# A change to a kernel

A Trainium2 kernel in Tile. Each change is traced through the code before it is run; then its result is given, and at the end why.

## The reference

~~~python
import numpy as np
import jax
import jax.numpy as jnp
def _softmax(x, axis=-1):
    return jax.nn.softmax(x, axis=axis)
def _gelu(x):
    return jax.nn.gelu(x, approximate=True)
def _silu(x):
    return jax.nn.silu(x)
def _sigmoid(x):
    return jax.nn.sigmoid(x)
def _layernorm(x, axis=-1, eps=1e-05):
    m = jnp.mean(x, axis=axis, keepdims=True)
    v = jnp.var(x, axis=axis, keepdims=True)
    return (x - m) / jnp.sqrt(v + eps)
def _scatter_add(tgt, idx, src, axis=0):
    return tgt.at[idx].add(src)
def _segment_sum(src, seg, n):
    return jax.ops.segment_sum(src, seg, n)
kernel_name = 'mk_cond_resid_d1_seqx_r2_c37050'
def setup_inputs(seed: int=0):
    np.random.seed(seed)
    _w = jnp.asarray
    def _rec_inputs():
        import jax
        import jax.numpy as jnp
        _rk = jax.random.key(seed)
        x = 7.22e-05 + 1 * jax.random.normal(jax.random.fold_in(_rk, 1), (8, 512, 1024), jnp.float32)
        _lenS = 512 - jax.random.randint(jax.random.fold_in(_rk, 7), (8,), 0, max(1, 512 // 4) + 1, jnp.int32)
        _lenS2 = 512 - jax.random.randint(jax.random.fold_in(_rk, 8), (8,), 0, max(1, 512 // 4) + 1, jnp.int32)
        cond_2048 = jax.random.bernoulli(jax.random.fold_in(_rk, 11), 0.5063, (8, 1024)).astype(jnp.float32)
        return (x, cond_2048)
    x, cond_2048 = _rec_inputs()
    def _L0_cond_setup():
        import jax, jax.numpy as jnp
        import numpy as np
        NH = 8
        NEG = -1e+30
        key = jax.random.key(seed)
        k1, k2, k3, k4 = jax.random.split(key, 4)
        B, D, T = (4, 512, 1024)
        x = jax.random.normal(k1, (B, D, T), dtype=jnp.float32)
        mask = jax.random.randint(k2, (B, T), 0, 2).astype(jnp.float32)
        lim = float(np.sqrt(6.0 / (D + D)))
        Wq = jax.random.uniform(k3, (D, D), dtype=jnp.float32, minval=-lim, maxval=lim)
        Wo = jax.random.uniform(k4, (D, D), dtype=jnp.float32, minval=-lim, maxval=lim)
        return {'x': x, 'mask': mask, 'Wq': Wq, 'Wo': Wo}
    _L0_cond_all = _L0_cond_setup()
    _L0_cond_in = {k: v for k, v in _L0_cond_all.items() if k in ('Wq', 'Wo')}
    del _L0_cond_all
    return {'x': x, 'cond_2048': cond_2048, 'L0_cond_Wq': _L0_cond_in['Wq'], 'L0_cond_Wo': _L0_cond_in['Wo']}
def reference(x, cond_2048, L0_cond_Wq, L0_cond_Wo):
    import jax
    import jax.numpy as jnp
    def _L0_cond_ref(x, mask, Wq, Wo):
        import jax, jax.numpy as jnp
        import numpy as np
        NH = 8
        NEG = -1e+30
        B, D, T = x.shape
        dk = D // NH
        scale = 1.0 / jnp.sqrt(jnp.asarray(dk, x.dtype))
        xt = jnp.transpose(x, (0, 2, 1))
        q = xt @ Wq.T
        qh = q.reshape(B, T, NH, dk).transpose(0, 2, 1, 3)
        scores = scale * jnp.einsum('bhqd,bhkd->bhqk', qh, qh)
        cmask = mask[:, None, None, :]
        rmask = mask[:, None, :, None]
        logits = (scores * cmask + (1.0 - cmask) * NEG) * rmask
        attn = jax.nn.softmax(logits, axis=-1)
        ctx = jnp.einsum('bhqk,bhkd->bhqd', attn, qh)
        ctx = ctx.transpose(0, 2, 1, 3).reshape(B, T, D)
        out = ctx @ Wo.T
        return jnp.transpose(out, (0, 2, 1))
    x = x + _L0_cond_ref(x, cond_2048, L0_cond_Wq, L0_cond_Wo)
    return x
_drawn_inputs = setup_inputs
def setup_inputs(seed=0):
    import zlib
    import numpy as np
    out = dict(_drawn_inputs(seed))
    spreads = {}
    factors = {}
    for name, (base, spread) in spreads.items():
        noise = np.random.default_rng([zlib.crc32(name.encode()), seed]).standard_normal(out[name].shape)
        drawn = base * np.exp(spread * noise) if base else spread * noise
        out[name] = jnp.asarray(drawn.astype(out[name].dtype))
    for name, factor in factors.items():
        out[name] = (out[name] * factor).astype(out[name].dtype)
    return out
~~~

## The kernel

This version passes the check below. Parts that the changes do not touch are left out, as marked.

~~~python
import math
from collections import deque
from contextlib import ExitStack
import concourse.bass as bass
import concourse.tile as tile
from concourse import mybir
from concourse.masks import make_identity
from concourse._compat import with_exitstack
F32 = mybir.dt.float32
I32 = mybir.dt.int32
AF = mybir.ActivationFunctionType
ALU = mybir.AluOpType
AX = mybir.AxisListType
PSUM = bass.MemoryType.PSUM
DRAM = bass.MemoryType.DRAM
NH = 8
NEG = -1e30
BIG = 3.0e38
Q = 32
NK = 576
TINY = 1e-26
@with_exitstack
def attention_of_all_tokens(ctx, tc, x, mask, out, ident, wqT, woT):
    nc = tc.nc
    B, D, T = x.shape
    P = 128
    DK = D // NH
    SCALE = 1.0 / math.sqrt(DK)
    ND = D // P
    NT = T // P
    NB = 512
# ... lines 32 to 34 left out
    sb = ctx.enter_context(tc.tile_pool(name="gsb", bufs=2))
    ps = ctx.enter_context(tc.tile_pool(name="gps", bufs=2, space=PSUM))
    dr = ctx.enter_context(tc.tile_pool(name="gdr", bufs=2, space=DRAM))
    def bank(name):
        return ps.tile([P, NB], F32, tag="t", name=name, bufs=4)
    xs, cqs, ncs, npens = {}, {}, {}, {}
    def load_batch(b):
        xs[b] = []
        for c in range(ND):
            xt = sb.tile([P, T], F32, tag="x", name=f"x_{b}_{c}", bufs=ND)
            nc.sync.dma_start(xt, x[b, c * P : (c + 1) * P, :])
            xs[b].append(xt)
    def load_mask(b):
        cq = sb.tile([P, NT], F32, tag="cq", name=f"cq_{b}")
        with nc.allow_non_contiguous_dma(reason="a column of the mask"):
# ... lines 50 to 62 left out
    def prep_tasks(b, pr):
        nm = f"{b}_{pr}"
        qT = sb.tile([P, T], F32, tag="qT", name=f"qT_{nm}", bufs=1)
        def project(n):
            cols = slice(n * NB, (n + 1) * NB)
            pq = bank(f"pq_{nm}_{n}")
# ... lines 69 to 79 left out
            for h in range(2):
                rows = slice(h * DK, (h + 1) * DK)
# ... lines 82 to 85 left out
                k2 = sb.tile([P, NB], F32, tag="k2", name=f"k2_{nm}_{h}", bufs=3)
                nc.gpsimd.tensor_tensor(k2, q2[:, 0:NB], ncs[b], ALU.mult)
                q2s[b, pr, h], k2s[b, pr, h] = q2, k2
        def values():
            v = sb.tile([P, T], F32, tag="v", name=f"v_{nm}", bufs=1)
            nc.vector.transpose(
                v.rearrange("p (j b) -> p b j", j=Q), qT.rearrange("p (b j) -> p b j", j=Q)
            )
            vds[b, pr] = dr.tile([P, T], F32, tag="vd", name=f"vd_{nm}", bufs=3)
# ... lines 95 to 97 left out
    def spread(b, pr, h):
        if (b, pr) not in vds:
            return
        v4 = sb.tile([P, DK, T // Q], F32, tag="v4", name=f"v4_{b}_{pr}_{h}", bufs=2)
        for a in range(A):
            nc.sync.dma_start(
                v4[a * Q : (a + 1) * Q, :, :].rearrange("i (d j) b -> i d (j b)", d=2),
                vds[b, pr][h * DK : (h + 1) * DK, :].rearrange("(d i) n -> i d n", i=Q),
            )
        v4s[b, pr, h] = v4
    es, rs, sums, ris, tes, rbs, cTs, avs = {}, {}, {}, {}, {}, {}, {}, {}
    def scores(u):
        b, pr, h, c = u
        nm = "%d_%d_%d_%d" % u
        q2, k2 = q2s[b, pr, h], k2s[b, pr, h]
        s = ps.tile([P, T], F32, tag="s", name=f"s_{nm}")
        for r in range(2):
            at = (c * P + r * NB) % T
            nc.tensor.matmul(
                s[:, r * NB : (r + 1) * NB],
                q2[r * DK : (r + 1) * DK, at : at + P],
                k2[r * DK : (r + 1) * DK, :],
# ... lines 120 to 122 left out
        if c == 0:
            sums[b, pr, h] = sb.tile([P, NT], F32, tag="sum", name=f"sum_{nm}")
            rs[b, pr, h] = sb.tile([P, T // Q, NT, Q], F32, tag="r", name=f"r_{nm}")
        e = sb.tile([P, T], F32, tag="e", name=f"e_{nm}", bufs=3)
        least = sb.tile([P, 1], F32, tag="least", name=f"least_{nm}", bufs=4)
        nc.vector.tensor_tensor_reduce(
            e, s, npens[b], cqs[b][:, c : c + 1], BIG, ALU.add, ALU.min, least
        )
        nc.scalar.activation(
            e, e, AF.Exp, bias=least, scale=-1.0, accum_out=sums[b, pr, h][:, c : c + 1]
        )
        es[u] = e
    def turn(u):
        b, pr, h, c = u
        nc.vector.transpose(
            rs[b, pr, h][:, :, c, :], es.pop(u).rearrange("p (b j) -> p b j", j=Q)
        )
    def invert(head):
        ris[head] = sb.tile([P, NT], F32, tag="ri", name="ri_%d_%d_%d" % head)
        nc.vector.reciprocal(ris[head], sums.pop(head))
    def shares(head):
        b, pr, h = head
        nm = "%d_%d_%d" % head
        ri = ris.pop(head)
        pt = bank(f"pr_{nm}")
        nc.tensor.transpose(pt[:NT, :P], ri, ident)
        rt = sb.tile([NT, P], F32, tag="rt", name=f"rt_{nm}")
        nc.scalar.copy(rt, pt[:NT, :P])
        row = dr.tile([NT, P], F32, tag="row", name=f"row_{nm}")
        nc.sync.dma_start(row, rt)
        if h == 0:
            rbs[b, pr] = sb.tile([P, T], F32, tag="rb", name=f"rb_{nm}", bufs=1)
        nc.sync.dma_start(
            rbs[b, pr][h * DK : (h + 1) * DK, :],
            row.rearrange("t p -> (t p)").partition_broadcast(DK),
        )
    def attend(head, part):
        b, pr, h = head
        nm = "%d_%d_%d" % head
        v4, r = v4s[head], rs[head]
        if part == 0:
            avs[head] = [bank(f"av_{nm}_{a}") for a in range(A)]
        av = avs[head]
        for g in range(part * A // 2, (part + 1) * A // 2):
            for t in range(NT):
                m = t % 2
                for a in range(A):
                    nc.tensor.matmul(
                        av[a][m * DK : (m + 1) * DK, 0 : NT * Q],
                        v4[a * Q : (a + 1) * Q, :, A * t + g],
                        r[a * Q : (a + 1) * Q, A * t + g, :, :].rearrange("p c j -> p (c j)"),
                        start=(g == 0 and t < 2),
                        stop=(g == A - 1 and t >= NT - 2),
# ... lines 176 to 178 left out
        rows = slice(h * DK, (h + 1) * DK)
        if h == 0:
            tes[b, pr] = [
                sb.tile([P, NT, A, Q], F32, tag=f"te{m}", name=f"te{m}_{nm}", bufs=1)
                for m in range(2)
            ]
            cTs[b, pr] = [
                sb.tile([P, NB], F32, tag="cT", name=f"cT_{nm}_{n}", bufs=10) for n in range(NN)
            ]
        te = tes[b, pr]
        for a in range(A):
            for m in range(2):
                nc.scalar.copy(
                    te[m][rows, :, a, :],
                    av[a][m * DK : (m + 1) * DK, 0 : NT * Q].rearrange("p (c j) -> p c j", j=Q),
# ... lines 194 to 196 left out
        for n in range(NN):
            cols = slice(n * NB, (n + 1) * NB)
            nc.gpsimd.tensor_tensor(
                flat[0][rows, cols], flat[0][rows, cols], flat[1][rows, cols], ALU.add
            )
            nc.gpsimd.tensor_tensor(
                cTs[b, pr][n][rows, :], flat[0][rows, cols], rbs[b, pr][rows, cols], ALU.mult
            )
        if h == 1 and pr == ND - 1:
            outs.extend(lambda ec=ec, n=n: output(b, ec, n) for n in range(NN) for ec in range(ND))
    def output(b, ec, n):
        nm = f"{b}_{ec}_{n}"
        cols = slice(n * NB, (n + 1) * NB)
        xr = sb.tile([P, NB], F32, tag="xr", name=f"xr_{nm}")
        nc.sync.dma_start(xr, x[b, ec * P : (ec + 1) * P, cols])
        po = bank(f"po_{nm}")
        for dc in range(ND):
            nc.tensor.matmul(
                po,
                woT[:, dc, ec * P : (ec + 1) * P],
                cTs[b, dc][n],
                start=(dc == 0),
                stop=(dc == ND - 1),
            )
        o = sb.tile([P, NB], F32, tag="o", name=f"o_{nm}")
        nc.scalar.copy(o, po)
        nc.gpsimd.tensor_tensor(o, o, xr, ALU.add)
        nc.gpsimd.dma_start(out[b, ec * P : (ec + 1) * P, cols], o)
    order = [(b, pr) for b in range(B) for pr in range(ND)]
    heads = [(b, pr, h) for b, pr in order for h in range(2)]
    preps, outs = deque(), deque()
    with tc.manual_schedule():
        load_batch(0)
# ... lines 230 to 232 left out
        for h in range(2):
            spread(*order[0], h)
        last = None
        for i in range(len(heads) + 1):
            head = heads[i] if i < len(heads) else None
            before = heads[i - 1] if i else None
            if head:
# ... lines 240 to 244 left out
                elif pr == ND - 2 and b + 1 < B:
                    load_batch(b + 1)
                    load_mask(b + 1)
            for s in range(NT // 2):
                for c in (2 * s, 2 * s + 1):
                    if head:
                        scores((*head, c))
                    if last:
                        turn(last)
                        if last[3] == NT - 1:
                            invert(last[:3])
                    last = (*head, c) if head else None
                if s in (1, 2) and before:
                    attend(before, s - 1)
                    if s == 2 and order.index(before[:2]) + 1 < len(order):
                        spread(*order[order.index(before[:2]) + 1], before[2])
                if s in (0, 3):
                    if preps:
                        preps.popleft()()
                    if outs and not (head and head[2] == 0):
                        outs.popleft()()
                if s == 0 and before:
# ... lines 267 to 274 stand in the diff
    DK = D // NH
    SCALE = 1.0 / math.sqrt(DK)
    ND = D // P
    NT = T // P
    NB = 512
    NN = T // NB
    G = NB // P
    A = P // Q
    KH = NK // 2
    sizes = [min(P, NK - c * P) for c in range(-(-NK // P))]
    NC = len(sizes)
    LAST = NC - 1
    assert sizes[LAST] == DK == P // 2
    W = NC * P
    sb = ctx.enter_context(tc.tile_pool(name="fsb", bufs=2))
    ps = ctx.enter_context(tc.tile_pool(name="fps", bufs=2, space=PSUM))
# ... lines 291 to 326 stand in the diff
            for d in range(ND):
                t = sb.tile([P, NB], F32, tag="x", name=f"x_{b}_{d}_{r}", bufs=NN * ND)
                nc.sync.dma_start(t, x[b, d * P : (d + 1) * P, r * NB : (r + 1) * NB])
                xs[b][d, r] = t
    def queries_of(b):
        valid = sb.tile([P, NK], F32, tag="valid", name=f"valid_{b}")
        nc.gpsimd.tensor_scalar(valid, count, kept[:, b : b + 1], None, ALU.is_lt)
        part = sb.tile([P, KH], F32, tag="part", name=f"part_{b}")
        for r in range(2):
# ... lines 336 to 342 stand in the diff
            nc.tensor.transpose(pt[:, d * P : (d + 1) * P], xs[b][d, r][:, at : at + P], ident)
# ... lines 344 to 368 stand in the diff
            xcs[b] = sb.tile([P, ND, NK], F32, tag="xc", name=f"xc_{b}", bufs=1)
        xin = xins[b][i]
        pt = bank(f"xc_{b}_{i}")
        for d in range(ND):
            nc.tensor.transpose(
                pt[:, d * n : (d + 1) * n], xin[:n, d * P : (d + 1) * P], ident[:n, :n]
            )
        nc.scalar.copy(
            xcs[b][:, :, i * P : i * P + n], pt[:, : ND * n].rearrange("p (d n) -> p d n", d=ND)
        )
        if i == LAST:
            mean = sb.tile([P, ND], F32, tag="mean", name=f"mean_{b}")
            nc.vector.tensor_tensor(mean, xbars[b][:, :, 0], xbars[b][:, :, 1], ALU.add)
            nc.vector.tensor_scalar(xcs[b][:, :, NK - 1], mean, 1.0 / T, None, ALU.mult)
    qTs, vs, tops, biases = {}, {}, {}, {}
    def project(pair, hf):
        b, pr = pair
        nm = f"{b}_{pr}"
        if hf == 0:
            qTs[pair] = sb.tile([P, W], F32, tag="qT", name=f"qT_{nm}", bufs=4)
        qT = qTs[pair]
        cols = slice(hf * KH, (hf + 1) * KH)
        pq = bank(f"pq_{nm}_{hf}")
        for d in range(ND):
            nc.tensor.matmul(
                pq[:, :KH],
                wqT[:, d, pr * P : (pr + 1) * P],
                xcs[b][:, d, cols],
                start=(d == 0),
                stop=(d == ND - 1),
# ... lines 399 to 405 stand in the diff
        v = sb.tile([P, NC, P], F32, tag="v", name=f"v_{nm}", bufs=4)
        for at, n in ((0, LAST), (LAST, 1)):
            pt = bank(f"v_{nm}_{at}")
            for i in range(n):
                c = at + i
                nc.tensor.transpose(
                    pt[:, i * P : (i + 1) * P], qT[:, c * P : (c + 1) * P], ident
                )
            nc.vector.tensor_copy(
                v[:, at : at + n, :], pt[:, : n * P].rearrange("p (c d) -> p c d", d=P)
# ... lines 416 to 422 stand in the diff
            sq.rearrange("p c (h d) -> p (c h) d", h=2),
            axis=AX.X,
            op=ALU.add,
# ... lines 426 to 443 stand in the diff
    def scores(pair, c):
        qT, nm = qTs[pair], "%d_%d_%d" % (*pair, c)
        heads = [slice(h * DK, (h + 1) * DK) for h in range(2)]
        keys = slice(c * P, c * P + sizes[c])
        if c < LAST:
            e = sb.tile([P, 2, 2, KH], F32, tag="e", name=f"e_{nm}", bufs=6)
        else:
            e = sb.tile([P, 1, 2, KH], F32, tag="el", name=f"el_{nm}")
            s = ps.tile([P, 2, NB], F32, tag="s", name=f"s_{nm}")
        for hf in range(2):
            queries = slice(hf * KH, (hf + 1) * KH)
            to = slice(0, P)
            if c < LAST:
                s = ps.tile([P, 2, NB], F32, tag="s", name=f"s_{nm}_{hf}")
            else:
                to = slice(hf * DK, (hf + 1) * DK)
            for h in range(2):
                nc.tensor.matmul(
                    s[to, h, :KH], qT[heads[h], keys], qT[heads[h], queries], start=True, stop=True
                )
            if c < LAST or hf == 1:
                nc.scalar.activation(
                    e[:, hf if c < LAST else 0, :, :],
                    s[:, :, :KH],
                    AF.Exp,
                    bias=biases[pair][:, c : c + 1],
                    scale=SCALE,
                )
        es[pair, c] = e
    def add_up(pair, c):
        b, pr = pair
# ... lines 475 to 481 stand in the diff
                e[:, :, h, :],
                (valid if c < LAST else part).rearrange("p (f k) -> p f k", k=KH),
                1.0,
                0.0,
                ALU.mult,
                ALU.add,
                sums[pr % 2][:, h, c : c + 1],
            )
    def attend(pair):
        nm = "%d_%d" % pair
        v = vs.pop(pair)
        av = ps.tile([P, 2, NB], F32, tag="av", name=f"av_{nm}", bufs=1)
        for c in range(NC):
            e = es[pair, c]
            for hf in range(2):
                for h in range(2):
                    head = slice(h * DK, (h + 1) * DK)
                    keys = slice(0, P) if c < LAST else slice(hf * DK, (hf + 1) * DK)
                    nc.tensor.matmul(
                        av[head, hf, :KH],
                        v[keys, c, head],
                        e[keys, hf if c < LAST else 0, h, :],
                        start=(c == 0),
                        stop=(c == LAST),
                    )
        avs[pair] = av
    def invert(pair):
        b, pr = pair
        acc, ri = sums[pr % 2], ris[pr % 2]
        pt = bank(f"half_{b}_{pr}")
        nc.tensor.matmul(pt[:, 0:2], halves, acc[:, :, LAST], start=True, stop=True)
        nc.vector.tensor_copy(acc[:, :, LAST], pt[:, 0:2])
        for h in range(2):
            nc.vector.tensor_tensor(acc[:, h, :], acc[:, h, :], pads[:, b, :], ALU.add)
        nc.vector.tensor_tensor(low, low, acc, ALU.min)
        nc.vector.tensor_scalar(acc, acc, TINY, None, ALU.max)
        nc.vector.reciprocal(ri[:, : 2 * NC], acc.rearrange("p h c -> p (h c)"))
        rt = sb.tile([P, Q], F32, tag="rt", name=f"rt_{b}_{pr}")
        nc.vector.transpose(rt, ri)
        row = dr.tile([2, NC, A, Q], F32, tag="row", name=f"row_{b}_{pr}")
        for a in range(A):
            nc.sync.dma_start(
                row[:, :, a, :].rearrange("h c j -> (h c) j"), rt[a * Q : a * Q + 2 * NC, :]
            )
        rb = sb.tile([P, W], F32, tag="rb", name=f"rb_{b}_{pr}")
        for h in range(2):
            nc.sync.dma_start(
                rb[h * DK : (h + 1) * DK, :],
                row[h].rearrange("c a j -> (c a j)").partition_broadcast(DK),
            )
        rbs[pair] = rb
    def contexts(pair):
        cT = sb.tile([P, NK], F32, tag="cT", name="cT_%d_%d" % pair, bufs=ND + 3)
        av, rb = avs.pop(pair), rbs.pop(pair)
        nc.vector.tensor_tensor(
            cT.rearrange("p (f k) -> p f k", f=2),
            av[:, :, :KH],
            rb[:, :NK].rearrange("p (f k) -> p f k", f=2),
            ALU.mult,
        )
# ... lines 542 to 548 stand in the diff
            ods[b] = dr.tile([NK, D], F32, tag="od", name=f"od_{b}")
        po = bank(f"po_{b}_{i}")
        for pr in range(ND):
            nc.tensor.matmul(
                po[:n, :],
                cTs[b, pr][:, i * P : i * P + n],
                woT[:, pr, :],
                start=(pr == 0),
                stop=(pr == ND - 1),
            )
        oc = sb.tile([P, D], F32, tag="oc", name=f"oc_{b}_{i}", bufs=4)
        nc.scalar.copy(oc[:n, :], po[:n, :])
        stores[0].append(
            lambda: nc.sync.dma_start(ods[b][i * P : i * P + n, :], oc[:n, :])
        )
    def load_rest(b):
        for r in range(NN):
            for d in range(ND):
                xr = sb.tile([P, NB], F32, tag="xr", name=f"xr_{b}_{r}_{d}", bufs=NN * ND)
                nc.sync.dma_start(xr, x[b, d * P : (d + 1) * P, r * NB : (r + 1) * NB])
                xrs[b, r, d] = xr
    def fetch(b):
        for i in range(NT):
            g = sb.tile([P, D], F32, tag="g", name=f"g_{b}_{i}", bufs=NT)
            nc.gpsimd.indirect_dma_start(
                out=g,
                out_offset=None,
                in_=ods[b],
                in_offset=bass.IndirectOffsetOnAxis(ap=origin[:, b, i : i + 1], axis=0),
            )
            gs[b, i] = g
    def finish(b, r, d):
        xr = xrs.pop((b, r, d))
        pt = bank(f"o_{b}_{r}_{d}")
        for i in range(G):
            nc.tensor.transpose(
                pt[:, i * P : (i + 1) * P], gs[b, r * G + i][:, d * P : (d + 1) * P], ident
            )
        nc.vector.tensor_tensor(xr, pt, xr, ALU.add)
        stores[0].append(
            lambda: nc.sync.dma_start(out[b, d * P : (d + 1) * P, r * NB : (r + 1) * NB], xr)
        )
    def issue_stores():
        for store in stores[1]:
            store()
        stores[1] = stores[0]
        stores[0] = []
# ... lines 596 to 602 stand in the diff
            front.append((0.6, lambda: values(ahead)))
# ... lines 604 to 610 stand in the diff
            if pr < 3:
                mine = {0: (0, 1), 1: (2, 3), 2: (4,)}[pr]
# ... lines 613 to 619 stand in the diff
        total = [max(0.1, sum(c for c, _ in x)) for x in lists]
        while lists[0] or lists[1]:
            k = 0 if lists[0] and (not lists[1] or t[0] / total[0] <= t[1] / total[1]) else 1
            cost, task = lists[k].popleft()
# ... lines 624 to 643 stand in the diff
            before = pairs[p - 1] if p else None
            todo = tasks_of(p)
            share = sum(t for t, _ in todo) / NC
            done = 0.0
            for c in range(NC):
                scores(pair, c)
                if c:
                    add_up(pair, c - 1)
                if c == 0 and before:
                    add_up(before, LAST)
# ... lines 654 to 670 stand in the diff
                    fetch(b - 1)
                while todo and (done < share * (c + 1) - 0.3 or c == LAST):
                    cost, task = todo.pop(0)
                    task()
                    done += cost
                issue_stores()
            attend(pair)
        last = pairs[-1]
        add_up(last, LAST)
        invert(last)
        issue_stores()
        load_rest(B - 1)
        worst = sb.tile([P, 1], F32, tag="worst", name="worst")
        nc.vector.tensor_reduce(worst, low.rearrange("p h c -> p (h c)"), axis=AX.X, op=ALU.min)
        pt = bank("worst_t")
        nc.tensor.transpose(pt[:1, :P], worst, ident)
        one = sb.tile([1, 1], F32, tag="one", name="one")
        nc.vector.tensor_reduce(one, pt[:1, :P], axis=AX.X, op=ALU.min)
        nc.vector.tensor_scalar(one, one, TINY, None, ALU.is_lt)
        nc.vector.tensor_copy(flag, one)
        contexts(last)
        for i in range(NC):
            output(B - 1, i)
            issue_stores()
        issue_stores()
        issue_stores()
        fetch(B - 1)
        for r in range(NN):
            for d in range(ND):
                finish(B - 1, r, d)
# ... lines 701 to 706 stand in the diff
    tc: tile.TileContext,
    x: bass.AP,
    mask: bass.AP,
    wq: bass.AP,
    wo: bass.AP,
    out: bass.AP,
):
    nc = tc.nc
# ... lines 715 to 811 stand in the diff
_INS = ['x', 'cond_2048', 'L0_cond_Wq', 'L0_cond_Wo']
_OUTS = [((8, 512, 1024), 'float32')]
def kernel(**inputs):
    import numpy as _np
    import concourse.bacc as _bacc
    import concourse.tile as _tile
    from concourse import mybir as _mybir
    from concourse.bass_utils import run_bass_kernel_spmd as _run
    nc = _bacc.Bacc("TRN2", target_bir_lowering=False, num_devices=1)
    arrays, args = {}, []
    for name in _INS:
        a = _np.ascontiguousarray(inputs[name])
        arrays[f"in_{name}_dram"] = a
        args.append(nc.dram_tensor(f"in_{name}_dram", a.shape, _mybir.dt.from_np(a.dtype), kind="ExternalInput").ap())
    for i, (shape, dtype) in enumerate(_OUTS):
        dt = _mybir.dt.from_np(_np.dtype(dtype))
        args.append(nc.dram_tensor(f"out_{i}_dram", shape, dt, kind="ExternalOutput").ap())
# ... lines 829 to 833 left out
~~~

## The check

Each version is built for the chip and then run in the instruction-level simulator with its race detector on. The run must end, and the outputs must be finite and agree with the reference within bounds. A version can fail by a data race, a semaphore race, a deadlock, NaN or inf, wrong values, a read of memory that it has not written, or a refusal by the build. The simulator fills memory that was never written with NaN and refuses most reads of bytes that still belong to an earlier tile. Tile gives a tile its slot at its first write; tiles of one tag take their slots in the order in which the code first writes them, while other ready work may be reordered; a deadlock over slots is found when the kernel is built.

## Change 1, to the kernel above

~~~diff
--- before.py
+++ after.py
@@ -267,8 +267,7 @@
                     shares(before)
         while outs:
             outs.popleft()()
-@with_exitstack
-def attention_of_kept_tokens(ctx, tc, x, out, ident, wqT, woT, kept, place, origin, flag):
+def attention_of_kept_tokens(ctx, tc, x, mask, wq, wo, out, ident, wqT, woT, verdict, flag):
     nc = tc.nc
     B, D, T = x.shape
     P = 128
@@ -291,36 +290,20 @@
     dr = ctx.enter_context(tc.tile_pool(name="fdr", bufs=2, space=DRAM))
     keep = ctx.enter_context(tc.tile_pool(name="keep", bufs=1))
     count = keep.tile([P, NK], F32, name="count")
-    nc.gpsimd.iota(
-        count, pattern=[[1, NK]], base=0, channel_multiplier=0, allow_small_or_imprecise_dtypes=True
-    )
     key = keep.tile([P, NC], F32, name="key")
-    nc.gpsimd.iota(
-        key, pattern=[[P, NC]], base=0, channel_multiplier=1, allow_small_or_imprecise_dtypes=True
-    )
-    nc.vector.tensor_scalar(key[DK:P, LAST:NC], key[DK:P, LAST:NC], float(-DK), None, ALU.add)
+    kept = keep.tile([P, B], F32, name="kept")
+    origin = keep.tile([P, B, NT], I32, name="origin")
     pads = keep.tile([P, B, NC], F32, name="pads")
-    for b in range(B):
-        nc.vector.tensor_scalar(pads[:, b, :], key, kept[:, b : b + 1], None, ALU.is_ge)
     pens = keep.tile([P, B, NC], F32, name="pens")
-    nc.vector.tensor_scalar(pens, pads, NEG, None, ALU.mult)
     halves = keep.tile([P, P], F32, name="halves")
-    for r in range(2):
-        rows = slice(r * DK, (r + 1) * DK)
-        for k in range(2):
-            nc.vector.tensor_copy(halves[rows, k * DK : (k + 1) * DK], ident[rows, rows])
-    nscale = keep.tile([1, P], F32, name="nscale")
-    nc.vector.memset(nscale, -SCALE)
     low = keep.tile([P, 2, NC], F32, name="low")
-    nc.vector.memset(low, 1.0)
-    sums, ris = [], []
-    for i in range(2):
-        sums.append(keep.tile([P, 2, NC], F32, name=f"sums_{i}"))
-        ris.append(keep.tile([P, Q], F32, name=f"ris_{i}"))
-        nc.gpsimd.memset(ris[i], 1.0)
+    sums = [keep.tile([P, 2, NC], F32, name=f"sums_{i}") for i in range(2)]
+    ris = [keep.tile([P, Q], F32, name=f"ris_{i}") for i in range(2)]
+    ranks = dr.tile([B * NT, P], F32, name="ranks", bufs=1)
     def bank(name):
         return ps.tile([P, NB], F32, tag="t", name=name)
-    xs, xbars, xds, xins, xcs, valids = {}, {}, {}, {}, {}, {}
+    xs, xbars, xds, xins, xcs, valids, searches = {}, {}, {}, {}, {}, {}, {}
+    stores = [[], []]
     def load_batch(b):
         xs[b] = {}
         for r in range(NN):
@@ -336,7 +319,7 @@
             rows = slice(r * DK, (r + 1) * DK)
             nc.gpsimd.tensor_copy(part[rows, :], valid[rows, r * KH : (r + 1) * KH])
         valids[b] = valid, part
-    def sort(b, i):
+    def turn(b, i):
         r, at = divmod(i * P, NB)
         pt = bank(f"xt_{b}_{i}")
         for d in range(ND):
@@ -344,25 +327,42 @@
         if i == 0:
             xds[b] = dr.tile([T, D], F32, tag="xd", name=f"xd_{b}")
             xbars[b] = sb.tile([P, ND, NN], F32, tag="xbar", name=f"xbar_{b}")
-        xt = sb.tile([P, D], F32, tag="xt", name=f"xt_{b}_{i}", bufs=4)
+        xt = sb.tile([P, D], F32, tag="xt", name=f"xt_{b}_{i}", bufs=5)
         nc.scalar.copy(xt, pt)
-        nc.gpsimd.indirect_dma_start(
-            out=xds[b],
-            out_offset=bass.IndirectOffsetOnAxis(ap=place[:, b, i : i + 1], axis=0),
-            in_=xt,
-            in_offset=None,
-        )
+        stores[0].append(lambda: nc.sync.dma_start(xds[b][i * P : (i + 1) * P, :], xt))
         if i % G == G - 1:
             for d in range(ND):
                 nc.vector.tensor_reduce(
                     xbars[b][:, d, r : r + 1], xs[b][d, r], axis=AX.X, op=ALU.add
                 )
-    def load_rows(b):
-        xins[b] = []
-        for i, n in enumerate(sizes):
-            xin = sb.tile([P, D], F32, tag="xin", name=f"xin_{b}_{i}", bufs=NC)
-            nc.sync.dma_start(xin[:n, :], xds[b][i * P : i * P + n, :])
-            xins[b].append(xin)
+    def load_ranks(b):
+        rank = sb.tile([P, T], F32, tag="rank", name=f"rank_{b}", bufs=1)
+        nc.sync.dma_start(
+            rank, ranks[b * NT : (b + 1) * NT, :].rearrange("c p -> (c p)").partition_broadcast(P)
+        )
+        found = sb.tile([P, NC], F32, tag="found", name=f"found_{b}")
+        source = sb.tile([P, NC], I32, tag="source", name=f"source_{b}")
+        searches[b] = rank, found, source
+    def search(b, i):
+        rank, found, source = searches[b]
+        junk = sb.tile([P, T], F32, tag="junk", name=f"junk_{b}_{i}", bufs=1)
+        col = slice(i, i + 1)
+        nc.vector.tensor_scalar(
+            junk, rank, key[:, col], 0.0, ALU.is_le, ALU.add, accum_out=found[:, col]
+        )
+        nc.vector.tensor_scalar(source[:, col], found[:, col], float(T - 1), None, ALU.min)
+    def gather(b, i):
+        n = sizes[i]
+        if i == 0:
+            xins[b] = []
+        xin = sb.tile([P, D], F32, tag="xin", name=f"xin_{b}_{i}", bufs=NC)
+        nc.gpsimd.indirect_dma_start(
+            out=xin[:n, :],
+            out_offset=None,
+            in_=xds[b],
+            in_offset=bass.IndirectOffsetOnAxis(ap=searches[b][2][:n, i : i + 1], axis=0),
+        )
+        xins[b].append(xin)
     def collect(b, i):
         n = sizes[i]
         if i == 0:
@@ -399,7 +399,7 @@
             )
         nc.scalar.copy(qT[:, cols], pq[:, :KH])
         if hf == 1:
-            nc.gpsimd.tensor_copy(qT[:, NK:W], qT[:, NK - DK : NK])
+            nc.scalar.copy(qT[:, NK:W], pq[:, KH - DK : KH])
     def values(pair):
         nm = "%d_%d" % pair
         qT = qTs[pair]
@@ -416,7 +416,7 @@
             )
         vs[pair] = v
         sq = sb.tile([P, NC, P], F32, tag="sq", name=f"sq_{nm}", bufs=1)
-        nc.gpsimd.tensor_tensor(sq, v, v, ALU.mult)
+        nc.vector.tensor_tensor(sq, v, v, ALU.mult)
         lengths = sb.tile([P, 2 * NC], F32, tag="len", name=f"len_{nm}")
         nc.vector.tensor_reduce(
             lengths,
@@ -426,18 +426,15 @@
         )
         tops[pair] = sb.tile([P, 1], F32, tag="top", name=f"top_{nm}")
         nc.vector.tensor_reduce(tops[pair], lengths, axis=AX.X, op=ALU.max)
-    def longest(pair):
-        nm = "%d_%d" % pair
-        pt = bank(f"top_{nm}")
-        nc.tensor.transpose(pt[:1, :P], tops[pair], ident)
-        tops[pair] = sb.tile([1, 1], F32, tag="top1", name=f"top1_{nm}")
-        nc.vector.tensor_reduce(tops[pair], pt[:1, :P], axis=AX.X, op=ALU.max)
     def bias_of(pair):
         b, pr = pair
-        pt = bank(f"bias_{b}_{pr}")
-        nc.tensor.matmul(pt[:, 0:1], nscale, tops.pop(pair), start=True, stop=True)
+        pt = bank(f"top_{b}_{pr}")
+        nc.tensor.matmul(
+            pt[:, :P], tops.pop(pair).to_broadcast([P, P]), ident, start=True, stop=True
+        )
         m = sb.tile([P, 1], F32, tag="m", name=f"m_{b}_{pr}")
-        nc.vector.tensor_copy(m, pt[:, 0:1])
+        nc.vector.tensor_reduce(m, pt[:, :P], axis=AX.X, op=ALU.max)
+        nc.vector.tensor_scalar(m, m, -SCALE, None, ALU.mult)
         biases[pair] = sb.tile([P, NC], F32, tag="bias", name=f"bias_{b}_{pr}")
         nc.vector.tensor_scalar(biases[pair], pens[:, b, :], m, None, ALU.add)
     es, avs, rbs, cTs = {}, {}, {}, {}
@@ -475,7 +472,7 @@
         valid, part = valids[b]
         e = es[pair, c]
         for h in range(2):
-            junk = sb.tile([P, NK], F32, tag="junk", name=f"junk_{b}_{pr}_{c}_{h}", bufs=1)
+            junk = sb.tile([P, T], F32, tag="junk", name=f"junk_{b}_{pr}_{c}_{h}", bufs=1)
             n = NK if c < LAST else KH
             nc.vector.tensor_tensor_reduce(
                 junk[:, :n].rearrange("p (f k) -> p f k", k=KH),
@@ -542,7 +539,6 @@
         nc.vector.tensor_copy(cT[:, NK - 1 : NK], qTs.pop(pair)[:, NK - 1 : NK])
         cTs[pair] = cT
     ods, gs, xrs = {}, {}, {}
-    stores = [[], []]
     def output(b, i):
         n = sizes[i]
         if i == 0:
@@ -596,7 +592,7 @@
     pairs = [(b, pr) for b in range(B) for pr in range(ND)]
     def tasks_of(p):
         b, pr = pairs[p]
-        front, back, end = [], [], []
+        first, front, back, end = [], [], [], []
         if p + 2 < len(pairs):
             ahead = pairs[p + 2]
             front = [(2.0, lambda hf=hf: project(ahead, hf)) for hf in range(2)]
@@ -604,7 +600,11 @@
         if b + 1 < B:
             if pr < 2:
                 mine = range(0, 5) if pr == 0 else range(5, NT)
-                back += [(0.5, lambda i=i: sort(b + 1, i)) for i in mine]
+                turns = [(0.5, lambda i=i: turn(b + 1, i)) for i in mine]
+                if pr == 0:
+                    back += turns
+                else:
+                    first = turns
             if pr == 2:
                 front = [(0.5, lambda i=i: collect(b + 1, i)) for i in range(NC)] + front
         if b > 0:
@@ -613,7 +613,7 @@
                 (back if pr else end).extend((3.6, lambda i=i: output(b - 1, i)) for i in mine)
             else:
                 back += [(0.5, lambda r=r, d=d: finish(b - 1, r, d)) for r in range(NN) for d in range(ND)]
-        return mix(front, back) + end
+        return first + mix(front, back) + end
     def mix(front, back):
         todo, t = [], [0.0, 0.0]
         lists = [deque(front), deque(back)]
@@ -624,20 +624,120 @@
             t[k] += cost
             todo.append((cost, task))
         return todo
-    with tc.manual_schedule():
+    def turn_weights(w, wT, nm):
+        for d in range(ND):
+            pt = bank(f"{nm}_t{d}")
+            for e in range(ND):
+                nc.tensor.transpose(
+                    pt[:, e * P : (e + 1) * P], w[e][:, d * P : (d + 1) * P], ident
+                )
+            nc.scalar.copy(wT[:, d, :], pt)
+    def early():
+        BC = B * NT
+        mrow = keep.tile([BC, P], F32, name="mrow")
+        nc.sync.dma_start(mrow, mask.rearrange("b (c p) -> (b c) p", p=P))
         load_batch(0)
+        ws = []
+        for w, nm in ((wq, "wq"), (wo, "wo")):
+            ws.append([])
+            for e in range(ND):
+                t = sb.tile([P, D], F32, tag="g", name=f"{nm}_{e}", bufs=NT)
+                nc.sync.dma_start(t, w[e * P : (e + 1) * P, :])
+                ws[-1].append(t)
+        make_identity(nc, ident)
+        ones = keep.tile([P, P], F32, name="ones")
+        nc.gpsimd.memset(ones, 1.0)
+        upto = keep.tile([P, P], F32, name="upto")
+        before = keep.tile([BC, B, NT], F32, name="before")
+        same = keep.tile([BC, B], F32, name="same")
+        def where(t, src, pattern, op, base, mult):
+            nc.gpsimd.affine_select(
+                t, src, pattern=pattern, compare_op=op, fill=0.0, base=base, channel_multiplier=mult
+            )
+        where(upto, ones, [[1, P]], ALU.is_ge, 0, -1)
+        where(same, ones[:BC, :B], [[-NT, B]], ALU.is_ge, 0, 1)
+        where(same, same, [[NT, B]], ALU.is_ge, NT - 1, -1)
+        nc.gpsimd.tensor_copy(before, same.unsqueeze(2).to_broadcast([BC, B, NT]))
+        where(before, before, [[NT, B], [1, NT]], ALU.is_gt, 0, -1)
+        nc.gpsimd.iota(
+            key, pattern=[[P, NC]], base=0, channel_multiplier=1, allow_small_or_imprecise_dtypes=True
+        )
+        nc.gpsimd.iota(
+            count,
+            pattern=[[1, NK]],
+            base=0,
+            channel_multiplier=0,
+            allow_small_or_imprecise_dtypes=True,
+        )
+        for ri in ris:
+            nc.gpsimd.memset(ri, 1.0)
+        totals = keep.tile([BC, 2], F32, name="totals")
+        spread = keep.tile([BC, 2, P], F32, name="spread")
+        odd = keep.tile([BC, P], F32, name="odd")
+        nc.vector.tensor_reduce(totals[:, 0:1], mrow, axis=AX.X, op=ALU.add)
+        nc.vector.tensor_tensor(odd, mrow, mrow, ALU.mult)
+        nc.vector.tensor_tensor(odd, odd, mrow, ALU.not_equal)
+        nc.vector.tensor_reduce(totals[:, 1:2], odd, axis=AX.X, op=ALU.add)
+        nc.vector.tensor_copy(spread, totals.unsqueeze(2).to_broadcast([BC, 2, P]))
+        pt = bank("mcol_t")
+        nc.tensor.transpose(pt[:, :BC], mrow, ident[:BC, :BC])
+        mcol = keep.tile([P, BC], F32, name="mcol")
+        nc.scalar.copy(mcol, pt[:, :BC])
+        pr = bank("rank_t")
+        nc.tensor.matmul(pr[:BC, :P], mcol, upto, start=True, stop=False)
+        nc.tensor.matmul(
+            pr[:BC, :P], before.rearrange("p b c -> p (b c)"), spread[:, 0, :], start=False, stop=True
+        )
+        pk = bank("kept_t")
+        nc.tensor.matmul(pk[:, 0:B], spread[:, 0, :], same, start=True, stop=True)
+        nc.tensor.matmul(pk[:, B : B + 1], spread[:, 1, :], ones[:BC, 0:1], start=True, stop=True)
+        rank = keep.tile([BC, P], F32, name="rank_row")
+        nc.scalar.copy(rank, pr[:BC, :P])
+        nc.sync.dma_start(ranks, rank)
+        load_ranks(0)
+        nc.vector.tensor_scalar(key[DK:P, LAST:NC], key[DK:P, LAST:NC], float(-DK), None, ALU.add)
+        nc.vector.tensor_copy(kept, pk[:, 0:B])
+        most = keep.tile([P, 2], F32, name="most")
+        nc.vector.tensor_scalar(most[:, 1:2], pk[:, B : B + 1], float(T), None, ALU.mult)
+        nc.vector.tensor_reduce(most[:, 0:1], kept, axis=AX.X, op=ALU.max)
+        nc.vector.tensor_tensor(most[:, 0:1], most[:, 0:1], most[:, 1:2], ALU.add)
+        nc.vector.tensor_scalar(verdict, most[:, 0:1], float(2 * T), None, ALU.min)
+        home = keep.tile([BC, P], F32, name="home")
+        nc.vector.tensor_scalar(home, rank, float(-NK), None, ALU.add)
+        nc.vector.tensor_tensor(home, home, mrow, ALU.mult)
+        nc.vector.tensor_scalar(home, home, float(NK - 1), None, ALU.add)
+        nc.vector.memset(low, 1.0)
+        nc.vector.memset(flag, 1)
+        for r in range(2):
+            rows = slice(r * DK, (r + 1) * DK)
+            for k in range(2):
+                nc.vector.tensor_copy(halves[rows, k * DK : (k + 1) * DK], ident[rows, rows])
+        for b in range(B):
+            nc.vector.tensor_scalar(pads[:, b, :], key, kept[:, b : b + 1], None, ALU.is_ge)
+        nc.vector.tensor_scalar(pens, pads, NEG, None, ALU.mult)
+        for i in range(NT):
+            turn(0, i)
+            issue_stores()
+        issue_stores()
+        for i in range(NC):
+            search(0, i)
+        pt = bank("home_t")
+        nc.tensor.transpose(pt[:, :BC], home, ident[:BC, :BC])
+        nc.vector.tensor_copy(origin, pt[:, :BC].rearrange("p (b c) -> p b c", c=NT))
+        turn_weights(ws[0], wqT, "wq")
+        turn_weights(ws[1], woT, "wo")
+    def late():
+        for i in range(NC):
+            gather(0, i)
         queries_of(0)
-        for i in range(NT):
-            sort(0, i)
-        load_rows(0)
         load_batch(1)
+        load_ranks(1)
         for i in range(NC):
             collect(0, i)
         for pair in pairs[:2]:
             for hf in range(2):
                 project(pair, hf)
             values(pair)
-            longest(pair)
             bias_of(pair)
         for p, pair in enumerate(pairs):
             b, pr = pair
@@ -654,17 +754,19 @@
                     invert(before)
                 if c == 2 and before:
                     contexts(before)
-                if 0 < p < len(pairs) - 1:
-                    if c == 0:
-                        longest(pairs[p + 1])
-                    if c == 1:
-                        bias_of(pairs[p + 1])
-                if pr == 0 and c == 1 and b + 1 < B:
-                    queries_of(b + 1)
-                if pr == 2 and c == 0 and b + 1 < B:
-                    load_rows(b + 1)
-                    if b + 2 < B:
-                        load_batch(b + 2)
+                if 0 < p < len(pairs) - 1 and c == 1:
+                    bias_of(pairs[p + 1])
+                if b + 1 < B:
+                    if pr == 0:
+                        search(b + 1, c)
+                        if c == 1:
+                            queries_of(b + 1)
+                    if pr == 1 and c == LAST:
+                        for i in range(NC):
+                            gather(b + 1, i)
+                if pr == 2 and c == 0 and b + 2 < B:
+                    load_batch(b + 2)
+                    load_ranks(b + 2)
                 if pr == 2 and c == 3 and b > 0:
                     load_rest(b - 1)
                 if pr == 3 and c == 0 and b > 0:
@@ -701,6 +803,7 @@
                 issue_stores()
         issue_stores()
         issue_stores()
+    return early, late
 @with_exitstack
 def kernel_body(
     ctx: ExitStack,
@@ -715,97 +818,22 @@
     B, D, T = x.shape
     P = 128
     ND = D // P
-    NT = T // P
-    NB = 512
     const = ctx.enter_context(tc.tile_pool(name="const", bufs=1))
     ident = const.tile([P, P], F32, name="ident")
-    make_identity(nc, ident)
     wqT = const.tile([P, ND, D], F32, name="wqT")
     woT = const.tile([P, ND, D], F32, name="woT")
-    kept = const.tile([P, B], F32, name="kept")
-    place = const.tile([P, B, NT], I32, name="place")
-    origin = const.tile([P, B, NT], I32, name="origin")
     verdict = const.tile([P, 1], I32, name="verdict")
     flag = const.tile([1, 1], I32, name="flag")
-    with tc.tile_pool(name="start", bufs=1) as sb, tc.tile_pool(
-        name="pstart", bufs=2, space=PSUM
-    ) as ps:
-        m = sb.tile([P, B, NT], F32, name="m")
-        with nc.allow_non_contiguous_dma(reason="the mask by tokens"):
-            nc.sync.dma_start(m, mask.rearrange("b (c p) -> p b c", p=P))
-        for w, wT, nm in ((wq, wqT, "wq"), (wo, woT, "wo")):
-            wn = sb.tile([P, ND, D], F32, name=f"{nm}_n")
-            nc.sync.dma_start(wn, w.rearrange("(c p) d -> p c d", p=P))
-            for d in range(ND):
-                pt = ps.tile([P, NB], F32, tag="t", name=f"{nm}_t{d}")
-                for e in range(ND):
-                    nc.tensor.transpose(
-                        pt[:, e * P : (e + 1) * P], wn[:, e, d * P : (d + 1) * P], ident
-                    )
-                nc.scalar.copy(wT[:, d, :], pt)
-        ones = sb.tile([P, P], F32, name="ones")
-        nc.gpsimd.memset(ones, 1.0)
-        earlier = sb.tile([P, P], F32, name="earlier")
-        nc.gpsimd.affine_select(
-            earlier,
-            ones,
-            pattern=[[1, P]],
-            compare_op=ALU.is_gt,
-            fill=0.0,
-            base=0,
-            channel_multiplier=-1,
-        )
-        token = sb.tile([P, NT], F32, name="token")
-        nc.gpsimd.iota(
-            token,
-            pattern=[[P, NT]],
-            base=0,
-            channel_multiplier=1,
-            allow_small_or_imprecise_dtypes=True,
-        )
-        cols = m.rearrange("p b c -> p (b c)")
-        odd = sb.tile([P, B * NT], F32, name="odd")
-        nc.vector.tensor_tensor(odd, cols, cols, ALU.mult)
-        nc.vector.tensor_tensor(odd, odd, cols, ALU.not_equal)
-        counts = ps.tile([P, 3, B, NT], F32, tag="n", name="counts", bufs=1)
-        for i, (left, right) in enumerate(((earlier, cols), (ones, cols), (ones, odd))):
-            nc.tensor.matmul(
-                counts[:, i, :, :].rearrange("p b c -> p (b c)"), left, right, start=True, stop=True
-            )
-        pos = sb.tile([P, B, NT], F32, name="pos")
-        nc.vector.tensor_copy(pos, counts[:, 0, :, :])
-        nc.vector.memset(kept, 0.0)
-        for c in range(NT):
-            nc.vector.tensor_tensor(pos[:, :, c], pos[:, :, c], kept, ALU.add)
-            nc.vector.tensor_tensor(kept, kept, counts[:, 1, :, c], ALU.add)
-        behind = sb.tile([P, B, NT], F32, name="behind")
-        at = sb.tile([P, B, NT], F32, name="at")
-        for b in range(B):
-            nc.vector.tensor_tensor(behind[:, b, :], token, pos[:, b, :], ALU.subtract)
-            nc.vector.tensor_scalar(
-                behind[:, b, :], behind[:, b, :], kept[:, b : b + 1], None, ALU.add
-            )
-        nc.vector.tensor_tensor(at, pos, behind, ALU.subtract)
-        nc.vector.tensor_tensor(at, at, m, ALU.mult)
-        nc.vector.tensor_tensor(at, at, behind, ALU.add)
-        nc.vector.tensor_copy(place, at)
-        nc.vector.tensor_scalar(at, pos, float(1 - NK), None, ALU.add)
-        nc.vector.tensor_tensor(at, at, m, ALU.mult)
-        nc.vector.tensor_scalar(at, at, float(NK - 1), None, ALU.add)
-        nc.vector.tensor_copy(origin, at)
-        most = sb.tile([P, 2], F32, name="most")
-        nc.vector.tensor_reduce(most[:, 0:1], kept, axis=AX.X, op=ALU.max)
-        nc.vector.tensor_reduce(
-            most[:, 1:2], counts[:, 2, :, :].rearrange("p b c -> p (b c)"), axis=AX.X, op=ALU.add
-        )
-        nc.vector.tensor_scalar(most[:, 1:2], most[:, 1:2], float(T), None, ALU.mult)
-        nc.vector.tensor_tensor(most[:, 0:1], most[:, 0:1], most[:, 1:2], ALU.add)
-        nc.vector.tensor_scalar(most[:, 0:1], most[:, 0:1], float(2 * T), None, ALU.min)
-        nc.vector.tensor_copy(verdict, most[:, 0:1])
-    nc.vector.memset(flag, 1)
-    choice = nc.values_load(verdict[0:1, 0:1], min_val=0, max_val=2 * T)
-    with tc.If(choice < NK):
-        attention_of_kept_tokens(tc, x, out, ident, wqT, woT, kept, place, origin, flag)
+    with ExitStack() as pools:
+        early, late = attention_of_kept_tokens(
+            pools, tc, x, mask, wq, wo, out, ident, wqT, woT, verdict, flag
+        )
+        with tc.manual_schedule():
+            early()
+        fit = nc.values_load(verdict[0:1, 0:1], min_val=0, max_val=2 * T)
+        with tc.If(fit < NK):
+            with tc.manual_schedule():
+                late()
     again = nc.values_load(flag[0:1, 0:1], min_val=0, max_val=1)
     with tc.If(again > 0):
         attention_of_all_tokens(tc, x, mask, out, ident, wqT, woT)
~~~

### Trace

**Step 1. The diff by hunk.**
- Head: `@with_exitstack` is dropped; `ctx` is now passed as `pools`. Arguments `mask, wq, wo, verdict` arrive; `kept`, `place` and `origin` leave.
- Setup: `keep` tiles are only declared, and their writes move to `early`. A DRAM tile `ranks` [64,128] is new.
- `sort` becomes `turn`: plain row stores to `xds`, deferred through `stores`; tag `xt` has 5 slots.
- `load_rows` becomes `load_ranks`, `search` and `gather`: tags `rank` (1), `found`, `source`, `junk` (1, now T wide), `xin` (5).
- `project`: the tail copy goes to ScalarE from `pq`. `values`: the square goes to VectorE.
- `longest` is merged into `bias_of`, one `t` bank, with a broadcast stationary operand.
- `tasks_of`: a `first` list is placed ahead of the mix.
- `turn_weights`, `early` and `late` are new; the pair loop calls `search`, `gather` and `load_ranks`.
- `kernel_body`: pools open outside the If, `early` before it and `late` inside it.

**Step 2. Rank arithmetic.** B=8, NT=8, so BC=64. `where(upto, ones, [[1, P]], ALU.is_ge, 0, -1)` keeps j-p>=0, so the first matmul gives an inclusive count within a chunk. `same` keeps 8b<=p<=8b+7. `before` also asks 8b+c-p>0, meaning earlier chunks of that batch. Their product with `spread[:, 0, :]` adds the totals. The pair has start=True then stop=True on the same [64,128] output, with no start in that bank between them. The shapes are [128,64]x[128,128] and [64,64]x[64,128], both giving [64,128]. `kept` comes from [64,128]x[64,8]. The integers are at most 1024, exact in fp32.

**Step 3. Does the search find the right token?** For slot k, `found` counts rank<=k. Tokens before the k-th kept one have inclusive rank <=k, and that token has k+1, so the count is its index. For k>=kept the count is 1024, clamped to 1023, a written row of `xds`. Such slots get `pads`=1 and `pens`=-1e30. With kept<=575, key 575 is always padded and `collect` replaces its column with the mean. The last chunk uses `searches[b][2][:n]` with n=64: keys 512..575, not the shifted half. `home` gives rank-1 for a kept token and 575 otherwise. Values agree with the reference's uniform attention for masked queries.

**Step 4. Is everything written before it is read?** `ident` is made before its first transpose. `mrow` precedes `totals`, `odd` and `mcol`. The affine selects write all of `upto`, `same` and `before`. `key` has its iota, then the shift, before `pads` and `search`. `count` precedes `queries_of(0)`, and `origin` precedes `fetch`. `halves` gets its four blocks from `ident`. The fallback reads `wqT` and `woT`, filled by `turn_weights` outside the If. `flag` is set to 1 in `early` and overwritten only by `late`. Nothing is missing.

**Step 5. PSUM slots.** Tag `t` has 2 banks, `s` has 2x2 and `av` 2: eight in all. In `early`, `mcol_t` takes slot 0 and `rank_t` slot 1. `kept_t` needs slot 0, whose last reader `nc.scalar.copy(mcol, ...)` is written earlier. `turn(0,0)` takes `rank_t`'s bank after the rank copy; `turn(0,1)` takes `kept_t`'s after `most[:, 1:2]`. The two starts in `kept_t` clear bits, not data, and neither result accumulates further. The pools leave with `pools` before the fallback opens its own.

**Step 6. Deferred stores against the `xt` slots.** In `early` a store is issued one turn late, so at most two are pending. After turn 7 its own call moves the store on, and the extra `issue_stores()` issues it; both lists are then empty. In pair 0 the mix is project, t0,t1,t2, project, t3,t4, values, total 7.1, share 1.42. The c=0 trip runs project; c=1 runs t0,t1; c=2 runs t2 and project; c=4 runs t3,t4. Stores t0,t1 go at the end of c=2 and t2 at c=3. In pair 1, share 1.22, t5,t6 run at c=0 and t7 at c=1, reusing slots 0,1,2, whose stores exist. Their own stores go by the end of c=2, before `gather` at c==4. With a batch behind, pr=1 has share 2.66 and all three turns at c=0. The lambdas capture locals of one `turn` call, so no late binding changes them.

**Step 7. Could a gather run before its rows landed?** On the Trainium skill's DMA page, only the completion semaphore orders a dependent DMA. The stores and the gather name the same tile `xds[b]`, so Tile has a write-read dependency; likewise `ranks` between `dma_start(ranks, rank)` and `load_ranks`. The index tile `source` is a named operand, written by VectorE before it. The order is closed by those operands, not by queue order.

**Step 8. Other tags.** `rank` has one slot: `load_ranks(b+2)` is at pr=2, after the five searches of b+1 at pr=0. `load_ranks(1)` follows `search(0, ...)`. `source` is read at pr=1 and next written a batch later. `x` has 8 slots: `load_batch(b+2)` at pr=2 follows turns and mean sums in pr<=1. `xin` was emptied by the previous `collect`. `g` has exactly 8 slots for 8 weight tiles; `fetch` comes much later. `junk` is T wide in both users, both on VectorE. `top` has two slots: `values` for p+2 replaces p's value, already consumed.

**Step 9. Operands.** `bias_of` computes out[m,n]=top[n], since the stationary operand repeats `top` across columns; the row maximum times -SCALE is the old bias. The step-0 dimension is free, not the partition one. The tail copy reads `pq[:, 224:288]`, which is q columns 512..575, the same bytes as before. ScalarE may read PSUM, and no new VectorE op has two PSUM inputs. `accum_out` on `tensor_scalar` with `ALU.add` should sum `(rank <= key) + 0.0`; the Trainium skill mentions an accumulator output for tensor_scalar but not how the builder reads the second operation.

**Step 10. SBUF.** The large `fsb` tags: x 16384, valid 4608, part 2304, xt 10240, rank 4096, junk 4096, xin 10240, xc 9216, qT 10240, v 10240, sq 2560, e 27648, el 4608, rt and rb 5376, cT 16128, oc 8192, xr 16384, g 16384, together 178944. Small tags add about 700, `keep` about 8600, const about 16960. The sum is near 205200 against about 212800, a margin of about 7.4 KiB.

**Step 11. Can queues block each other, or the If cut a dependency?** In `early`, Sync issues loads, then `ranks` (after ACT's copy), `load_ranks(0)`, then the stores. ACT's copy needs PE, which needs `spread` from VectorE, which needs only `mrow`. No arrow returns. Tiles written before the If (`xds[0]`, `xbars[0]`, `source`) are read inside it. The producers always run, so waits inside the branch can be met. How slot release is booked across that border is not visible here.

**Step 12. Weighing.** No fault followed from the values, slots, banks or space. The riskiest new access is the gather of `xds[b]` with index `searches[b][2]`; the deferred stores issued before pr=1, c==LAST and the shared tile names close it. What is left is the If border and the accumulator form. A pass is expected.

Verdict before the run: it passes the check (chance of passing: 80 in 100).

### Result

The version passed the check.

## Why change 1 passed

A near version produced NaN or inf:

~~~text
NonfiniteError: xd_1_548 has 24576 nan elements, 37.5% of the runs that the gather moves
~~~

From that version to this one:

~~~diff
--- before.py
+++ after.py
@@ -593,5 +593,5 @@
     def tasks_of(p):
         b, pr = pairs[p]
-        front, back, end = [], [], []
+        first, front, back, end = [], [], [], []
         if p + 2 < len(pairs):
             ahead = pairs[p + 2]
@@ -601,5 +601,9 @@
             if pr < 2:
                 mine = range(0, 5) if pr == 0 else range(5, NT)
-                back += [(0.5, lambda i=i: turn(b + 1, i)) for i in mine]
+                turns = [(0.5, lambda i=i: turn(b + 1, i)) for i in mine]
+                if pr == 0:
+                    back += turns
+                else:
+                    first = turns
             if pr == 2:
                 front = [(0.5, lambda i=i: collect(b + 1, i)) for i in range(NC)] + front
@@ -610,5 +614,5 @@
             else:
                 back += [(0.5, lambda r=r, d=d: finish(b - 1, r, d)) for r in range(NN) for d in range(ND)]
-        return mix(front, back) + end
+        return first + mix(front, back) + end
     def mix(front, back):
         todo, t = [], [0.0, 0.0]
~~~

The easiest place to break was `gather(b + 1, i)` at `pr == 1 and c == LAST`. A dependency can only cover stores already issued, and `turn` defers its store two `issue_stores()` calls. The protecting lines are `first = turns` and `return first + mix(front, back) + end`. In pair 1 (share 1.22), turns 5 and 6 run at c=0 and turn 7 at c=1, so the last store goes out at the end of c=2, before the gather.

In the near version, the mix is project, turn 5, turn 6, project, turn 7, values. Against thresholds 0.92, 2.14, 3.36 and 4.58, turn 7 is left for c=4. There, the gather stands ahead of the task loop, so rows 896 to 1023 of `xds[1]` are still unwritten when it reads those of them that its index names. The message fits: 24576 elements are 48 rows of 512, and 48 of 128 is 37.5%. Likely this is the fourth gather, slots 384 to 511, whose last 48 slots point at tokens from 896 on; the message does not name the chunk. The rule, issue the store before the read, comes from the code's order; the NaN fill is the simulator's.

The trace in hindsight. Step 6 decided it: it ran the task budget, put turn 7 at c=1 with its store by the end of c=2, and set that before the gather at c=4. Step 7 adds the tile dependency, which helps only because step 6 had the stores issued first.

One false detail is in step 6, "reusing slots 0,1,2": in allocation order, the eight turns of `early` come first, so batch 1's turns 5, 6 and 7 are allocations 13, 14 and 15, on slots 3, 4 and 0 of five. The stores they must follow are unchanged.

Steps 9 and 11 left the accumulator form and the If border open. The pass settles both for the build and simulator only; nothing was run on a chip.

To carry over. When stores are deferred through a list and tasks are spread by a cost budget, run the budget for the pair with the least other work and check that the last store is issued before the gather written at a fixed trip.
